# A change to a kernel

A Trainium2 kernel in raw Bass. Each change is traced through the code before it is run; then its result is given, and at the end why.

## The inputs

From the reference program:

~~~python
kernel_name = 'mk_seq_postln_d1_jaxref_r8_7190a7'
_drawn_inputs = setup_inputs
def setup_inputs(seed: int=0):
    np.random.seed(seed)
    _w = jnp.asarray
    def _L0_attn_setup():
        import jax, jax.numpy as jnp
        import numpy as np
        B, T, C, H = (2, 256, 128, 16)
        R = 32
        LORA_SCALE = 0.5
        HD = C // H
        def lora_linear(x, w, b, la, lb):
            return x @ w.T + b + LORA_SCALE * (x @ la.T @ lb.T)
        key = jax.random.key(seed)
        ks = jax.random.split(key, 8)
        std = 0.02
        return {'x': jax.random.normal(ks[0], (B, T, C), jnp.float32), 'w_attn': jax.random.normal(ks[1], (3 * C, C), jnp.float32) * std, 'b_attn': jnp.zeros((3 * C,), jnp.float32), 'la_attn': jax.random.normal(ks[2], (R, C), jnp.float32) * std, 'lb_attn': jax.random.normal(ks[3], (3 * C, R), jnp.float32) * std, 'w_proj': jax.random.normal(ks[4], (C, C), jnp.float32) * std, 'b_proj': jnp.zeros((C,), jnp.float32), 'la_proj': jax.random.normal(ks[5], (R, C), jnp.float32) * std, 'lb_proj': jax.random.normal(ks[6], (C, R), jnp.float32) * std}
    _L0_attn_in = _L0_attn_setup()
    def _L0_ffn_setup():
        import jax, jax.numpy as jnp
        import numpy as np
        NUM_EXPERTS = 8
        TOP_K = 2
        B, T, D, F = (4, 256, 128, 352)
        key = jax.random.key(seed)
        ks = jax.random.split(key, 5)
        return {'x': jax.random.normal(ks[0], (B, T, D), dtype=jnp.float32), 'router_w': jax.random.normal(ks[1], (D, NUM_EXPERTS), dtype=jnp.float32) * 0.02, 'gate_proj': jax.random.normal(ks[2], (NUM_EXPERTS, D, F), dtype=jnp.float32) * 0.02, 'up_proj': jax.random.normal(ks[3], (NUM_EXPERTS, D, F), dtype=jnp.float32) * 0.02, 'down_proj': jax.random.normal(ks[4], (NUM_EXPERTS, F, D), dtype=jnp.float32) * 0.02}
    _L0_ffn_in = _L0_ffn_setup()
    _d = {'L0_attn_x': _L0_attn_in['x'], 'L0_attn_w_attn': _L0_attn_in['w_attn'], 'L0_attn_b_attn': _L0_attn_in['b_attn'], 'L0_attn_la_attn': _L0_attn_in['la_attn'], 'L0_attn_lb_attn': _L0_attn_in['lb_attn'], 'L0_attn_w_proj': _L0_attn_in['w_proj'], 'L0_attn_b_proj': _L0_attn_in['b_proj'], 'L0_attn_la_proj': _L0_attn_in['la_proj'], 'L0_attn_lb_proj': _L0_attn_in['lb_proj'], 'L0_ffn_router_w': _L0_ffn_in['router_w'], 'L0_ffn_gate_proj': _L0_ffn_in['gate_proj'], 'L0_ffn_up_proj': _L0_ffn_in['up_proj'], 'L0_ffn_down_proj': _L0_ffn_in['down_proj']}
    _x0 = _d['L0_attn_x']
    _d['L0_attn_x'] = jax.random.normal(jax.random.fold_in(jax.random.key(seed), 1), (4, 512, 128), dtype=_x0.dtype)
    del _x0
    return _d
def setup_inputs(seed=0):
    import zlib
    import numpy as np
    out = dict(_drawn_inputs(seed))
    spreads = {'L0_attn_b_attn': (0.0, 0.398), 'L0_attn_b_proj': (0.0, 0.1)}
    factors = {'L0_attn_w_attn': 8.0,
     'L0_attn_la_attn': 8.0,
     'L0_attn_lb_attn': 8.0,
     'L0_attn_la_proj': 8.0,
     'L0_attn_lb_proj': 8.0,
     'L0_ffn_router_w': 8.0,
     'L0_ffn_gate_proj': 8.0,
     'L0_ffn_up_proj': 8.0,
     'L0_ffn_down_proj': 8.0}
    for name, (base, spread) in spreads.items():
        noise = np.random.default_rng([zlib.crc32(name.encode()), seed]).standard_normal(out[name].shape)
        drawn = base * np.exp(spread * noise) if base else spread * noise
        out[name] = jnp.asarray(drawn.astype(out[name].dtype))
    for name, factor in factors.items():
        out[name] = (out[name] * factor).astype(out[name].dtype)
    return out
~~~

## The kernel

This version passes the check below. Parts that the changes do not touch are left out, as marked.

~~~python
from contextlib import ExitStack
import math
import concourse.bass as bass
from concourse import mybir
ALU = mybir.AluOpType
ACT = mybir.ActivationFunctionType
F32 = mybir.dt.float32
BF16 = mybir.dt.bfloat16
I32 = mybir.dt.int32
U32 = mybir.dt.uint32
AX_X = mybir.AxisListType.X
P = 128
# ... lines 13 to 18 left out
):
    B, T, C = x.shape
# ... lines 21 to 24 left out
    SCALE = float(D) ** -0.5
    EPS = 1e-5
    NEG = -3.0e38
    E = router_w.shape[1]
    F = gate_proj.shape[2]
    TOKENS = B * T
    NT = TOKENS // P
    TB = T // P
    HQ = 4
# ... lines 34 to 39 left out
    HALF = P // 2
# ... lines 41 to 43 left out
    REGION = TOKENS + 2 * P
    MAX_TILES = TOKENS // P
    ET = (2 * TOKENS + E * (P - 1)) // P
    def sure_tiles(batches):
        return -(-(2 * batches * T - E * (P - 1)) // P)
# ... lines 49 to 59 stand in the diff
    chosen = chosen_scratch.rearrange("(j b p t) c -> j b p t c", j=2, b=B, p=P)
    with ExitStack() as ctx:
        def sb(name, shape, dt=F32):
            return ctx.enter_context(nc.sbuf_tensor(name, shape, dt))
        def pb(name, shape, dt=F32):
            return ctx.enter_context(nc.psum_tensor(name, shape, dt))
        def sem(name):
            return ctx.enter_context(nc.semaphore(name))
        X = sb("X", [P, NT, C])
# ... lines 69 to 82 left out
        before = sb("before", [P, P], BF16)
# ... lines 84 to 97 left out
        EARLY = 8 * T
        early = sb("early", [P, EARLY])
# ... lines 100 to 102 left out
        def reuse(*shape):
            n = 1
            for extent in shape:
                n *= extent
            flat = early[:, early_taken[0]:early_taken[0] + n]
            early_taken[0] += n
            assert early_taken[0] <= EARLY
            names = "abcd"[:len(shape)]
            return flat.rearrange(f"p ({' '.join(names)}) -> p {' '.join(names)}",
                                  **{name: extent for name, extent in zip(names[1:], shape[1:])})
# ... lines 113 to 118 left out
        MAX_ROWS = PARTS * (HQ // 2) * HB
# ... lines 120 to 126 left out
        Y = reuse(TB, C)
        yT = reuse(T)
        XR = reuse(TB, C)
        stats = sb("stats", [P, TB, 6])
        mv2 = sb("mv2", [P, B, TB, 2])
        veps2 = sb("veps2", [P, B, TB])
        rstd2 = sb("rstd2", [P, B, TB])
# ... lines 134 to 140 left out
        x1T = reuse(T)
        rows = sb("rows", [P, 2, 2, TB, ROW])
        numbers = sb("numbers", [P, 2, NT], I32)
# ... lines 144 to 158 left out
        over = reuse(E, MAX_TILES)
        counts = sb("counts", [P, PHASES, E])
# ... lines 161 to 167 left out
        euler = sb("euler", [P, TB])
        lower = sb("lower", [P, LISTS, LISTS])
        products = reuse(LISTS, LISTS)
        ends = sb("ends", [P, LISTS])
# ... lines 172 to 177 stand in the diff
        expert_of = sb("expert_of", [P, ET], I32)
        row_of = sb("row_of", [P, ET], I32)
        fill_f = sb("fill_f", [P, E])
        fill_row = sb("fill_row", [P, E], I32)
        region_f = sb("region_f", [P, E])
        fill = sb("fill", [P, 2, ROW])
# ... lines 184 to 188 left out
        early_parts, late_parts = parts_in(early[:, 0:2 * PARTS * T]), parts_in(down_flat[:, 0:2 * PARTS * T])
# ... lines 190 to 203 left out
        xg, ys = old_stacks(Qs, ET, ROW), old_stacks(Ks, ET, C)
        back_halves = [stack[:, QPB * (B - 1):G].rearrange("p g c t -> p (g c t)").bitcast(F32)
                       .rearrange("p (b j t c) -> p b j t c", b=B // 2, j=2, t=TB) for stack in (Qs, Ks)]
        def back(b, j, t0=0, t1=TB):
            return back_halves[b % 2][:, b // 2, j, t0:t1]
# ... lines 209 to 214 stand in the diff
        x_loaded = [sem(f"x_loaded{b}") for b in range(B)]
        consts_ready, ident_ready, ident0, mask_ready = sem("consts_ready"), sem("ident_ready"), sem("ident0"), sem("mask_ready")
        ones_ready, masks_loaded = sem("ones_ready"), sem("masks_loaded")
# ... lines 218 to 237 left out
        xb_ready, lists_ready = sem("xb_ready"), sem("lists_ready")
        fT_full, fT_out, proj_full = sem("fT_full"), sem("fT_out"), sem("proj_full")
        dchain = sem("dchain")
        stats_ready, veps_ready, rstd_ready = sem("stats_ready"), sem("veps_ready"), sem("rstd_ready")
# ... lines 242 to 248 left out
        tables_ready = [sem(f"tables_ready{p}") for p in range(PHASES)]
        counted = sem("counted")
        experts_loaded = sem("experts_loaded")
        xg_loaded = [sem(f"xg_loaded{i}") for i in range(RING)]
        xgT_full, xgT_ready = sem("xgT_full"), sem("xgT_ready")
        gate_full, gu_full, silu_done, h_ready = sem("gate_full"), sem("gu_full"), sem("silu_done"), sem("h_ready")
        weights_ready, y_full, ys_ready = sem("weights_ready"), sem("y_full"), sem("ys_ready")
# ... lines 256 to 262 stand in the diff
        NU = len(S_UNITS)
        MASKED_FROM = G - 2
        def q_slot(g, u):
# ... lines 266 to 268 left out
        def s_view(n, i, at):
            return slot[n][:, :].rearrange("p (c k) -> p c k", c=2)[:, :, at:at + (i + 1) * HALF]
        def t_view(u, n):
            kb, _, heads = T_UNITS[u]
            return slot[n][:, :].rearrange("p (a c k) -> p a c k", a=2, k=[512, 512, 256, 128][kb])[:, :, 0:heads // 2, 0:PW[kb]]
        def p_view(par, kb):
            return Pt[:, par, POFF[kb]:POFF[kb] + HQ * PW[kb]].rearrange("p (h q) -> p h q", h=HQ)
        def number_column(b, j):
            return rows[:, b % 2, j, :, C:C + 1].rearrange("p t a -> p (t a)").bitcast(I32)
# ... lines 278 to 299 left out
        def free_rows(a):
            return slice(HALF * a + PRODUCTS, HALF * a + PRODUCTS + BLOCK * PARTS, BLOCK)
        def clear_stacks(eng, b):
            for stack in (Qs, Ks):
                last = eng.memset(stack[:, QPB * b:QPB * (b + 1)].rearrange("p g c t -> p (g c t)").bitcast(I32), 0)
            last.then_inc(cleared[b], 1)
        FIRST_RESULTS = 6
        def expert_steps(step):
            for s in range(ET + 1):
# ... lines 309 to 311 left out
        def _(sp):
            sp.dma_start(X[:, 0:TB, :], x_tiles[:, 0:TB, :]).then_inc(x_loaded[0], 16)
# ... lines 314 to 316 left out
            for b in range(1, B):
                sp.dma_start(X[:, b * TB:(b + 1) * TB, :], x_tiles[:, b * TB:(b + 1) * TB, :]).then_inc(x_loaded[b], 16)
# ... lines 319 to 365 left out
            for g in range(6, G):
                store_maxrows(g)
                if g == 6 + E // 2:
# ... lines 369 to 374 stand in the diff
                ring = j % RING
                at = first_row(j)
                if j >= RING:
                    sp.wait_ge(xg_loaded[ring], 16 * (j // RING))
                sp.dma_start(xg[:, j, :], rows_scratch[bass.ds(at, P), :]).then_inc(xg_loaded[ring], 16)
# ... lines 380 to 383 left out
            for j in range(TILES_FROM[1]):
# ... lines 385 to 387 left out
            for j in range(TILES_FROM[1], TILES_FROM[2] - E // 2):
                load_rows(j)
            sp.wait_ge(fills_ready, 1)
            for e in range(E):
                if e % 2 == 0:
                    load_rows(TILES_FROM[2] - E // 2 + e // 2)
                at = sp.value_load(fill_row[0:1, e:e + 1], min_val=e * REGION, max_val=e * REGION + TOKENS)
                sp.dma_start(rows_scratch[bass.ds(at, 2 * P), :].rearrange("(p a) c -> p (a c)", a=2),
                             fill[:, :, :].rearrange("p a c -> p (a c)")).then_inc(filled, 16)
# ... lines 397 to 399 left out
            for j in range(TILES_FROM[2], ET):
                load_rows(j)
            for j in range(OLD_TILES - RING, OLD_TILES):
                sp.wait_ge(y_scattered[j % RING], 16 * (j // RING + 1))
            for b in range(B - 1):
# ... lines 405 to 420 stand in the diff
            pool.dma_start(RW[:, :], router_w).then_inc(rw_loaded, 16)
            pool.memset(identf[:, :], 0.0).then_inc(ident0, 1)
            pool.memset(pick[:, :], 0.0).then_inc(ident0, 1)
            pool.memset(tri[:, :], 0.0).then_inc(ident0, 1)
            pool.wait_ge(ident0, 3)
            pool.affine_select(out=identf[:, :], in_=identf[:, :], compare_op=ALU.not_equal, fill=1.0,
                               base=0, pattern=[[-1, P]], channel_multiplier=1).then_inc(ident_ready, 1)
            middle = pick[:, HALF:2 * HALF]
            pool.affine_select(out=middle, in_=middle, compare_op=ALU.not_equal, fill=1.0,
                               base=0, pattern=[[-1, HALF]], channel_multiplier=1).then_inc(ident0, 1)
            pool.wait_ge(ident0, 4)
            pool.affine_select(out=middle, in_=middle, compare_op=ALU.not_equal, fill=1.0,
                               base=-HALF, pattern=[[-1, HALF]], channel_multiplier=1).then_inc(consts_ready, 1)
            upper = tri[0:HALF, :]
            pool.affine_select(out=upper, in_=upper, compare_op=ALU.is_ge, fill=NEG,
                               base=0, pattern=[[-1, P]], channel_multiplier=1).then_inc(mask_ready, 1)
            pool.wait_ge(ident_ready, 1)
            pool.tensor_copy(identb[:, :], identf[:, :]).then_inc(consts_ready, 1)
            for h in range(2):
                other = slice(HALF * (1 - h), HALF * (2 - h))
# ... lines 441 to 445 left out
            pool.affine_select(out=upper, in_=upper, compare_op=ALU.is_ge, fill=NEG,
                               base=-HALF, pattern=[[1, P]], channel_multiplier=-1).then_inc(mask_ready, 1)
            pool.memset(ones_rows[:, :].bitcast(I32), ONE_ONE).then_inc(ones_ready, 1)
# ... lines 449 to 464 left out
            pool.affine_select(out=before[:, :], in_=onesb[:, :], compare_op=ALU.is_gt, fill=0.0,
                               base=0, pattern=[[1, P]], channel_multiplier=-1)
            pool.iota(lanes[:, :, :], pattern=[[0, TB], [1, E]], base=0, channel_multiplier=0,
                      allow_small_or_imprecise_dtypes=True)
            pool.iota(numbers[:, :, :].rearrange("p j (b t) -> p j b t", b=B), pattern=[[TOKENS, 2], [T, B], [1, TB]], base=0,
                      channel_multiplier=TB)
# ... lines 471 to 476 stand in the diff
            pool.memset(lower[:, :, :], 1.0).then_inc(ident0, 1)
            pool.wait_ge(ident0, 7)
            pool.affine_select(out=lower[:, :, :], in_=lower[:, :, :], compare_op=ALU.is_ge, fill=0.0,
                               base=0, pattern=[[1, LISTS], [-1, LISTS]], channel_multiplier=0)
            pool.memset(fill[:, :, :], 0.0).then_inc(ident0, 1)
            pool.wait_ge(ident0, 8)
            pool.memset(fill[:, :, C:C + 1].bitcast(I32), NO_ROW).then_inc(lists_ready, 1)
# ... lines 484 to 487 left out
            def add_bias(b):
                pool.wait_ge(xT_full, b + 1)
                for t in range(b * TB, (b + 1) * TB):
                    last = pool.tensor_tensor(X[:, t, :], X[:, t, :], bp_rows[:, :], ALU.add)
                last.then_inc(xb_ready, 1)
            def value_bias(b):
                pool.wait_ge(values_out, b + 1)
                for t in range(TB):
                    last = pool.tensor_tensor(V9[:, QPB * b:QPB * (b + 1), t, :, 0:D],
                                              values[:, b, t * C:(t + 1) * C].rearrange("p (i h d) -> p i h d", i=QPB, h=HQ),
                                              bv_rows[:, :].rearrange("p (i h d) -> p i h d", i=QPB, h=HQ), ALU.add)
                last.then_inc(v_out, 1)
            def late_rests(n):
                b, s = 2 + n // 2, n % 2
                pool.wait_ge(qk_out, n + 1)
                pool.tensor_tensor(qk[:, b - 2, s, :], qk[:, b - 2, s, :], parts[b][:, s, 0, :], ALU.subtract).then_inc(late_rest, 1)
            def split_max(g):
# ... lines 505 to 512 left out
                pool.tensor_tensor(r, m, p[0], ALU.subtract).then_inc(mchain, 1)
# ... lines 514 to 516 left out
                pool.tensor_tensor(p[2], r, p[1], ALU.subtract).then_inc(mparts_ready, 1)
            def select(g, kb):
                pool.wait_ge(exp_done, NU * g + [2, 4, 5, 6][kb])
                v = p_view(g % 2, kb)[:, :, 0:P]
                pool.affine_select(out=v, in_=v, compare_op=ALU.is_ge, fill=0.0, base=0,
                                   pattern=[[0, HQ], [1, P]], channel_multiplier=-1).then_inc(selected, 1)
            def inverse_deviation(b):
                pool.wait_ge(stats_ready, b + 1)
                pool.tensor_scalar(veps[:, :], mv[:, :, 1], EPS, None, ALU.add).then_inc(veps_ready, 1)
                pool.wait_ge(veps_ready, b + 1)
                pool.tensor_tensor(rstd[:, :], veps[:, :], minus_half[:, :], ALU.pow).then_inc(rstd_ready, 1)
            def number_rows(b):
# ... lines 529 to 534 left out
                pool.tensor_copy(X[:, b * TB:(b + 1) * TB, :], rows[:, b % 2, 0, :, 0:C]).then_inc(numbered, 1)
# ... lines 536 to 543 left out
            def gates(b):
                first, second = (rows[:, b % 2, j, :, C + 1] for j in range(2))
# ... lines 546 to 551 left out
                pool.tensor_scalar(gap[:, :], egap[:, :], 1.0, None, ALU.add).then_inc(gate_chain, 1)
# ... lines 553 to 555 left out
                pool.tensor_tensor(second, first, egap[:, :], ALU.mult).then_inc(gates_done, 1)
# ... lines 557 to 647 left out
            pool.wait_ge(exp_done, NU * G)
            scatter_rows(B - 2, 3)
            for tile in range(4):
                pool.wait_ge(gate_full, tile + 1)
# ... lines 652 to 657 stand in the diff
                pool.indirect_dma_start(chosen_scratch, bass.IndirectOffsetOnAxis(xg[:, j, C:C + 1].bitcast(U32), 0),
                                        ys[:, j, :], None, bounds_check=2 * TOKENS - 1,
                                        oob_is_err=False).then_inc(y_scattered[ring], 16)
            inverse_deviation(B - 1)
# ... lines 662 to 669 left out
            scatter_rows(B - 1, 1)
            at = FIRST_RESULTS + 2
            for n, rows_ in ((0, (2,)), (1, (3, 4)), (2, (5,)), (3, (6, 7))):
                pool.wait_ge(ys_ready, at + n)
# ... lines 674 to 693 stand in the diff
        @block.scalar
        def _(act):
            act.dma_start(LB[:, 3, :], lb_proj).then_inc(lb_loaded, 16)
            for s in range(2):
# ... lines 698 to 727 left out
            copy_high(0, 0, slot[0][:, 0:T])
            copy_high(0, 1, slot[0][:, T:2 * T])
            copy_high(1, 0, slot[2][:, 0:T])
            copy_high(1, 1, slot[2][:, T:2 * T])
            copy_values(0, slot[1][:, T:2 * T])
            copy_values(1, slot[1][:, 0:T])
# ... lines 734 to 816 left out
            def silu(s):
# ... lines 818 to 821 left out
                act.activation(sg[:, two, :], slot[two][:, 0:NFC * P], ACT.Silu).then_inc(silu_done, 1)
            def weigh(j):
                act.wait_ge(y_full, j + 1)
                act.activation(ys[:, j, :], pvo[:, 0:C], ACT.Copy, scale=xg[:, j, C + 1:C + 2]).then_inc(ys_ready, 1)
            def expert_step(s):
                if s == 6:
                    copy_scores(B - 1)
                if s < ET:
# ... lines 830 to 835 left out
                    copy_x1(B - 1)
                if s >= 1:
                    weigh(s - 1)
# ... lines 839 to 856 stand in the diff
            def link(instruction):
                instruction.then_inc(dchain, 1)
                chain[0] += 1
                dve.wait_ge(dchain, chain[0])
# ... lines 861 to 864 left out
            dve.tensor_scalar(lbT[:, :, :].rearrange("r j p -> r (j p)"), slot[1][0:LORA_R, 0:T], LORA_SCALE, None,
                              ALU.mult).then_inc(weights_out, 1)
            dve.wait_ge(weights_full, 2)
            for j in range(2):
                for _, _, n0, n1 in PIECES:
                    last = dve.tensor_copy(WTf[:, j, n0:n1].rearrange("p (a d g) -> p a d g", a=2, d=D),
                                           slot[2][:, j * C + n0:j * C + n1].rearrange("p (g a d) -> p a d g", a=2, d=D))
            last.then_inc(first_weights, 1)
            for j in range(2):
                dve.tensor_copy(WT[:, j, :].rearrange("p (a d g) -> p a d g", a=2, d=D),
                                slot[2][:, j * C:(j + 1) * C].rearrange("p (g a d) -> p a d g", a=2, d=D))
            dve.tensor_copy(WT[:, 2, :], slot[2][:, 2 * C:3 * C]).then_inc(weights_out, 1)
            def split(b, s, out):
                high, mid, low = (parts[b][:, s, e, :] for e in range(PARTS))
                dve.wait_ge(high_out[s], b + 1)
                dve.scalar_tensor_tensor(out=out, in0=slot[2 * b][:, s * T:(s + 1) * T], scalar=(bqk if b else bqkf)[:, s:s + 1], in1=high,
                                         op0=ALU.add, op1=ALU.subtract).then_inc(split_rest, 1)
# ... lines 882 to 884 left out
                dve.tensor_tensor(low, out, mid, ALU.subtract).then_inc(low_out[s], 1)
# ... lines 886 to 888 left out
            def late_lows(n):
                b, s = 2 + n // 2, n % 2
                dve.wait_ge(late_mid, n + 1)
                dve.tensor_tensor(parts[b][:, s, 2, :], qk[:, b - 2, s, :], parts[b][:, s, 1, :], ALU.subtract).then_inc(low_out[s], 1)
            def row_max(g, u):
# ... lines 894 to 896 left out
                for i, at in S_UNITS[u]:
                    last = dve.tensor_reduce(negm[:, g % 2, :, i], s_view(q_slot(g, u), i, at), AX_X, ALU.max, negate=True)
                last.then_inc(max_done, 1)
            def normalize(g):
# ... lines 901 to 905 left out
                dve.tensor_tensor(Y[:, :, i * HQ * D:(i + 1) * HQ * D].rearrange("p t (h d) -> p t h d", h=HQ), v[:, :, :, 0:D],
                                  rl[:, :, :].rearrange("p t (h a) -> p t h a", a=1).broadcast_to([P, TB, HQ, D]),
                                  ALU.mult).then_inc(y_done, 1)
            def statistics(src, mean_variance, t0=0, t1=TB):
                for t in range(t0, t1):
                    last = dve.bn_stats(stats[:, t, :], src[:, t, :])
                link(last)
                for t in range(t0, t1):
                    last = dve.bn_aggr(mean_variance[:, t, :], stats[:, t, :])
                last.then_inc(stats_ready, 1)
            def residual(b):
                dve.wait_ge(xb_ready, b + 1)
                dve.wait_ge(proj_full, b + 1)
                dve.tensor_tensor(XR[:, :, :].rearrange("p t c -> p (t c)"), bank(b),
                                  X[:, b * TB:(b + 1) * TB, :].rearrange("p t c -> p (t c)"), ALU.add).then_inc(residual_done, 1)
            def deviations(b):
                dve.wait_ge(residual_done, b + 1)
                statistics(XR, mv)
            def shift_mean(b):
                dve.wait_ge(rstd_ready, b + 1)
                dve.scalar_tensor_tensor(out=shift1[:, :], in0=mv[:, :, 0], scalar=-1.0, in1=rstd[:, :],
                                         op0=ALU.mult, op1=ALU.mult).then_inc(shift1_ready, 1)
            def choose_two(b):
# ... lines 929 to 931 left out
                link(last)
                for t in range(TB):
                    last = dve.max_index(topi[:, t, :], top[:, t, :], sc[:, t, :])
                dve.tensor_tensor(gap[:, :], top[:, :, 1], top[:, :, 0], ALU.subtract).then_inc(gap_ready, 1)
                link(last)
            def mark_chosen(b):
                link(dve.tensor_copy(topf[:, :, :].rearrange("p j t -> p t j"), topi[:, :, 0:2]))
                for j in range(2):
                    last = dve.tensor_tensor(hot[:, j], lanes[:, :, :],
                                             topf[:, j, :].rearrange("p (t a) -> p t a", a=1).broadcast_to([P, TB, E]), ALU.is_equal)
                link(last)
                link(dve.tensor_tensor(hots[:, :, :], hot[:, 0], hot[:, 1], ALU.add))
                with nc.allow_low_precision(reason="counts up to four are exact in bf16"):
                    dve.tensor_reduce(hot_sum[:, :], hots[:, :, :].rearrange("p t e -> p e t"), AX_X, ALU.add).then_inc(hot_ready, 1)
# ... lines 946 to 948 left out
            def rank_rows(b):
# ... lines 950 to 952 left out
                for j in range(2):
                    last = dve.tensor_tensor(ranks[:, j], hot[:, j], bank(b)[:, 0:TB * E].rearrange("p (t e) -> p t e", e=E), ALU.mult)
                last.then_inc(prefix_read, 1)
            def place_rows(b):
                dve.wait_ge(prefix_read, b + 1)
                link(dve.tensor_reduce(rank[:, :, :], ranks[:, :, :, :], AX_X, ALU.add))
                dve.tensor_tensor(carry[:, :], carry[:, :], hot_sum[:, :], ALU.add)
                if b >= 2:
                    dve.wait_ge(scattered[b - 2], 2 * TB * 16)
                dve.scalar_tensor_tensor(out=place[:, b % 2], in0=topf[:, :, :], scalar=float(REGION), in1=rank[:, :, :],
                                         op0=ALU.mult, op1=ALU.add).then_inc(place_ready, 1)
            def whole_tiles(out, p, rounding):
                link(dve.scalar_tensor_tensor(out=over[:, :, :], in0=steps16[:, :, :], scalar=float(rounding),
                                              in1=counts[:, p].rearrange("p (e a) -> p e a", a=1).broadcast_to([P, E, MAX_TILES]),
                                              op0=ALU.add, op1=ALU.is_lt))
                return dve.tensor_reduce(out, over[:, :, :], AX_X, ALU.add)
# ... lines 969 to 985 left out
            def lists_passed(p):
# ... lines 987 to 989 left out
                link(dve.tensor_tensor(past_p, tile_no[:, 0:n, 0:1].broadcast_to([P, n, lists]), over_tiles(ends[:, 0:lists]), ALU.is_ge))
                link(dve.tensor_tensor(pastn_p, past_p, over_tiles(to_next[:, 0:lists]), ALU.mult))
            def tiles_lists(p):
                _, _, past_p, pastn_p, expert_p, first_p, _ = list_of(p)
                dve.tensor_reduce(expert_p, past_p, AX_X, ALU.add)
                link(dve.tensor_reduce(first_p, pastn_p, AX_X, ALU.add))
            def tiles_firsts(p):
                lists, n, past_p, _, expert_p, first_p, behind_p = list_of(p)
                link(dve.scalar_tensor_tensor(out=first_p, in0=tile_no[:, 0:n, 0], scalar=starts[:, 0:1], in1=first_p,
                                              op0=ALU.add, op1=ALU.subtract))
                if lists == LISTS:
                    link(dve.tensor_scalar(behind_p, first_p, -1.0, finish[:, LISTS - 1:LISTS], ALU.mult, ALU.add))
                    link(dve.tensor_tensor(behind_p, behind_p, past_p[:, :, LISTS - 1], ALU.mult))
                    link(dve.tensor_tensor(first_p, first_p, behind_p, ALU.add))
            def tiles_rows(p):
                lists, n, past_p, _, expert_p, first_p, _ = list_of(p)
                first = TILES_FROM[p]
                if lists == LISTS:
                    link(dve.scalar_tensor_tensor(out=expert_p, in0=past_p[:, :, E - 1], scalar=-float(E), in1=expert_p,
                                                  op0=ALU.mult, op1=ALU.add))
                    link(dve.tensor_scalar(expert_p, expert_p, float(E - 1), None, ALU.min))
                link(dve.tensor_scalar(first_p, first_p, float(P), None, ALU.mult))
                dve.tensor_copy(expert_of[:, first:first + n], expert_p)
                dve.scalar_tensor_tensor(out=row_of[:, first:first + n], in0=expert_p, scalar=float(REGION), in1=first_p,
                                         op0=ALU.mult, op1=ALU.add).then_inc(tables_ready[p], 1)
            def lists_stopped(p):
                n = list_of(p)[1]
                link(dve.tensor_tensor(started[:, :], ends[:, 0:E], left[:, 0:E], ALU.subtract))
                link(dve.tensor_scalar(started[:, :], started[:, :], -1.0, float(n), ALU.mult, ALU.add))
                link(dve.scalar_tensor_tensor(out=now[:, :], in0=started[:, :], scalar=0.0, in1=left[:, 0:E], op0=ALU.max, op1=ALU.min))
                link(dve.tensor_tensor(done_tiles, done_tiles, now[:, :], ALU.add))
# ... lines 1021 to 1027 left out
            def old_tiles():
                link(whole_tiles(finish[:, 0:E], PHASES - 2, 0))
                link(dve.tensor_copy(starts[:, E:LISTS], finish[:, 0:E]))
            def fills():
                link(dve.tensor_tensor(fill_f[:, :], counts[:, PHASES - 1], region_f[:, :], ALU.add))
# ... lines 1033 to 1067 left out
            dve.wait_ge(lists_ready, 1)
# ... lines 1069 to 1084 left out
            def copy_weights(j):
                if j == 0:
                    dve.wait_ge(experts_loaded, 16 * 4 * E)
                if j in TILES_FROM:
                    dve.wait_ge(tables_ready[TILES_FROM.index(j)], 1)
# ... lines 1090 to 1093 left out
            def hidden(s):
                two = s % 2
                dve.wait_ge(silu_done, s + 1)
                dve.wait_ge(gu_full, s + 1)
# ... lines 1098 to 1103 stand in the diff
                    copy_weights(s + 1)
                if s == 0:
                    normalize(G - 1)
                if s == 6:
# ... lines 1108 to 1110 left out
                if s == 9:
                    list_lengths(PHASES - 1)
                if s == 10:
                    list_ends(PHASES - 1)
                if s == 11:
                    lists_passed(PHASES - 1)
                if s == 12:
                    tiles_lists(PHASES - 1)
                if s == 13:
# ... lines 1120 to 1125 stand in the diff
                    residual(B - 1)
                    deviations(B - 1)
                if s == 3:
                    shift_mean(B - 1)
                if s == 6:
                    mark_chosen(B - 1)
# ... lines 1132 to 1150 stand in the diff
                                         op0=ALU.mult, op1=ALU.mult).then_inc(shift_ready, 1)
# ... lines 1152 to 1170 stand in the diff
                pe.wait_ge(x_loaded[b], 16)
                if b:
                    pe.wait_ge(xT_out, b)
                for t in range(TB):
                    last = pe.transpose(misc[:, t * P:(t + 1) * P], X[:, b * TB + t, :], identf[:, :])
# ... lines 1176 to 1179 left out
            for j in range(4):
                last = pe.transpose(slot[1][0:LORA_R, j * P:(j + 1) * P], LB[:, j, :], identf[:, :])
            last.then_inc(weights_full, 1)
            pe.wait_ge(w_loaded, 16)
            for j in range(3):
                pe.matmul(slot[2][:, j * C:(j + 1) * C], WA[:, j, :], identf[:, :], start=(j == 0), stop=False, skip_group_check=True)
            pe.wait_ge(la_loaded, 16)
            pe.wait_ge(weights_out, 1)
            pe.matmul(slot[2][:, 0:3 * C], LA[:, 0, :], lbT[:, 0:3, :].rearrange("r j p -> r (j p)"), start=False, stop=True,
                      skip_group_check=True).then_inc(weights_full, 1)
# ... lines 1190 to 1198 left out
            project_qk(0, 0, slot[0][:, 0:T])
            project_qk(0, 1, slot[0][:, T:2 * T])
            pe.wait_ge(weights_out, 2)
            pe.wait_ge(xT_out, 2)
            project_qk(1, 0, slot[2][:, 0:T])
            project_qk(1, 1, slot[2][:, T:2 * T])
            project_values(0, slot[1][:, T:2 * T])
            project_values(1, slot[1][:, 0:T])
            transpose_x(2)
            pe.wait_ge(late_loaded, 16 * LATE_DMAS)
            pe.matmul(pvo[:, 0:C], WP[:, :], identf[:, :], start=True, stop=False, skip_group_check=True)
            pe.matmul(pvo[:, 0:C], LA[:, 1, :], lbT[:, 3, :], start=False, stop=True, skip_group_check=True).then_inc(weights_full, 1)
            def half(tile, a):
# ... lines 1212 to 1216 left out
            def scores_q(g, u):
                for n, (i, at) in enumerate(S_UNITS[u]):
                    v = s_view(q_slot(g, u), i, at)
                    for a, c, h in QUARTERS:
                        pe.matmul(v[HALF * h:HALF * (h + 1), c, i * HALF:(i + 1) * HALF], half(pick, a)[:, HALF:2 * HALF], half(tri, a)[:, 0:HALF],
                                  start=(n == 0), stop=False, skip_group_check=True)
                for i, at in S_UNITS[u]:
                    v = s_view(q_slot(g, u), i, at)
                    for a, c, h in QUARTERS:
                        last = pe.matmul(v[HALF * h:HALF * (h + 1), c, :], half(Qs, a)[:, g, c, i * HALF:(i + 1) * HALF],
                                         half(Ks, a)[:, g, c, 0:(i + 1) * HALF], start=False, stop=True, skip_group_check=True)
                last.then_inc(scores_for_max, 1)
            def scores_k(g, u):
# ... lines 1230 to 1232 left out
                if masked:
                    for a in range(2):
                        dst, picked, mask = mask_piece(v[:, a, :, 0:P], half(pick, a)[:, 0:P], half(tri_after, a))
                        pe.matmul(dst, picked, mask, start=True, stop=False, skip_group_check=True)
                    for a in range(2):
                        dst, picked, mask = mask_piece(v[:, a, :, 0:HALF], half(pick, a)[:, HALF:3 * HALF], half(tri_after, a)[:, HALF:P])
                        pe.matmul(dst, picked, mask, start=False, stop=False, skip_group_check=True)
                for c in range(heads // 2):
                    for a in range(2):
                        row = HALF * a
                        last = pe.matmul(v[:, a, c, :], Ks[row:row + HALF, g, h0 // 2 + c, kb * P:(kb + 1) * P],
                                         Qs[row:row + HALF, g, h0 // 2 + c, kb * P:T], start=not masked, stop=True,
                                         skip_group_check=masked)
                last.then_inc(scores_for_exp, 1)
            def transpose_max(g):
                pe.wait_ge(mparts_ready, g + 1)
                first, second = (mparts[:, g % 2, MAX_ROWS * c:MAX_ROWS * (c + 1)] for c in range(2))
                pe.matmul(misc[0:MAX_ROWS, 0:P], first, identb[:, :], start=True, stop=False, skip_group_check=True)
                pe.matmul(misc[0:MAX_ROWS, 0:P], second, swap[:, :], start=False, stop=True, skip_group_check=True).then_inc(mT_full, 1)
# ... lines 1252 to 1290 left out
            def count_before(b):
# ... lines 1292 to 1300 left out
                pe.matmul(bank(b)[:, TB * E:TB * E + E], onesb[:, :], hot_sum[:, :], start=False, stop=True,
                          skip_group_check=True).then_inc(prefix_full, 1)
# ... lines 1303 to 1463 left out
            for g in range(G - 2):
# ... lines 1465 to 1472 left out
                if g == 4:
                    pe.wait_ge(lists_ready, 1)
# ... lines 1475 to 1477 left out
            def transpose_rows(j):
                ring = j % RING
                pe.wait_ge(xg_loaded[ring], 16 * (j // RING + 1))
                if j >= 1:
                    pe.wait_ge(xgT_ready, j)
                pe.transpose(misc[:, 0:P], xg[:, j, 0:C], identf[:, :]).then_inc(xgT_full, 1)
            def gate_up(s):
# ... lines 1485 to 1489 left out
                for w, full in enumerate((gate_full, gu_full)):
                    for k, (f0, fn) in enumerate(FC):
                        last = pe.matmul(slot[two][0:fn, w * T + k * P:w * T + (k + 1) * P], GU_now[:, two, w, f0:f0 + fn], xgT[:, two, :],
                                         start=True, stop=True)
                    last.then_inc(full, 1)
            def down(j, e):
                pe.wait_ge(h_ready, j + 1)
                if j >= 1:
                    pe.wait_ge(ys_ready, j)
                for k, (f0, fn) in enumerate(FC):
# ... lines 1500 to 1505 stand in the diff
            def expert_step(s):
                if s + 1 == TILES_FROM[1]:
                    pe.wait_ge(tables_ready[1], 1)
                if s == 0:
                    experts[0] = expert_number(0)
                if s + 1 < ET:
                    transpose_rows(s + 1)
                if s < ET:
# ... lines 1514 to 1523 left out
                if s + 1 < ET:
                    if s + 1 == TILES_FROM[2]:
                        pe.wait_ge(tables_ready[2], 1)
# ... lines 1527 to 1532 stand in the diff
                    route(B - 1)
            pe.wait_ge(experts_loaded, 16 * 4 * E)
            weighted_values(G - 1, 1)
            pe.wait_ge(tables_ready[0], 1)
            pe.wait_ge(y_done, G - 1)
            transpose_rows(0)
# ... lines 1539 to 1544 stand in the diff
_OUTS = [((4, 512, 128), 'float32')]
def kernel(**inputs):
    import numpy as _np
    import concourse.bacc as _bacc
# ... lines 1549 to 1565 left out
~~~

## The check

Each version is built for the chip and then run in the instruction-level simulator with its race detector on. The run must end, and the outputs must be finite and agree with the reference within bounds. A version can fail by a data race, a semaphore race, a deadlock, NaN or inf, wrong values, a read of memory that it has not written, or a refusal by the build. The simulator fills memory that was never written with NaN and refuses most reads of bytes that still belong to an earlier tile.

## Change 1, to the kernel above

~~~diff
--- before.py
+++ after.py
@@ -49,11 +49,14 @@
     TILES_FROM = (0, sure_tiles(B - 2), sure_tiles(B - 1), ET)
     PHASES = len(TILES_FROM) - 1
     OLD_TILES = (2 * (B - 1) * T + E * (P - 1)) // P
+    ADDED = 3
+    FIRST_ADDED = ET - ADDED
     LISTS = 2 * E
     ROW = C + 2
     NO_ROW = 1 << 20
     ONE_ONE = 0x3F803F80
     RING = 8
+    assert FIRST_ADDED >= OLD_TILES
     assert (T, C, TB, QPB) == (512, P, 4, 4) and PRODUCTS < BLOCK and PARTS <= D
     x_tiles = x.rearrange("b (t p) c -> p (b t) c", p=P)
     out_tiles = out.rearrange("b (t p) c -> p (b t) c", p=P)
@@ -172,6 +175,10 @@
         tile_no = sb("tile_no", [P, ET, 1])
         past = reuse((ET - TILES_FROM[PHASES - 1]) * LISTS)
         pastn = reuse((ET - TILES_FROM[PHASES - 1]) * LISTS)
+        token_no = reuse(T)
+        targets = early[:, 0:ADDED * T].rearrange("p (n t) -> p n t", n=ADDED)
+        target = sb("target", [P, ADDED])
+        second = sb("second", [P, ADDED])
         expert_f = sb("expert_f", [P, ET])
         first_f = sb("first_f", [P, ET])
         behind = sb("behind", [P, ET])
@@ -209,6 +216,9 @@
         slot = [pb(f"slot{i}", [P, 2 * T]) for i in range(3)]
         pvo = pb("pvo", [P, T])
         misc = pb("misc", [P, T])
+        def added_bank(t0, t1):
+            at = t0 // (TB // 2) * T
+            return slot[2][:, at + t0 % (TB // 2) * C:at + (t0 % (TB // 2) + t1 - t0) * C]
         def bank(b):
             return misc[:, :] if b < B - 1 else slot[2][:, T:2 * T]
         lb_loaded, w_loaded, la_loaded, late_loaded, bqk_loaded = sem("lb_loaded"), sem("w_loaded"), sem("la_loaded"), sem("late_loaded"), sem("bqk_loaded")
@@ -256,7 +266,8 @@
         y_scattered = [sem(f"y_scattered{i}") for i in range(RING)]
         back_loaded = [sem(f"back_loaded{i}") for i in range(B)]
         shift_ready, norm2, last_half, out_stored = sem("shift_ready"), sem("norm2"), sem("last_half"), sem("out_stored")
-        rows_done, late_back = sem("rows_done"), sem("late_back")
+        results_cleared, targets_ready, added_full = sem("results_cleared"), sem("targets_ready"), sem("added_full")
+        shared_adds = sem("shared_adds")
         gate_chain, gates_done = sem("gate_chain"), sem("gates_done")
         S_UNITS = [((7, 0),), ((6, 0),), ((5, 0),), ((4, 0),), ((3, 0), (2, T // 2)), ((1, 0), (0, T // 2))]
         T_UNITS = [(0, 0, 2), (0, 2, 2), (1, 0, 2), (1, 2, 2), (2, 0, 4), (3, 0, 4)]
@@ -369,6 +380,11 @@
                     sp.wait_ge(stacks_loaded[3], 16 * STACK_DMAS)
                 if g < 6 + E:
                     load_expert(g - 6)
+                if g == 6 + E:
+                    sp.wait_ge(lists_ready, 1)
+                    for j in range(2):
+                        for t in range(0, TB, 2):
+                            sp.dma_start(chosen[j, B - 1, :, t:t + 2], fill[:, :, 0:C]).then_inc(results_cleared, 16)
             def first_row(j):
                 return sp.value_load(row_of[0:1, bass.ds(j, 1)], min_val=0, max_val=E * REGION - P)
             def load_rows(j):
@@ -405,16 +421,16 @@
                 for j in range(2):
                     sp.dma_start(back(b, j), chosen[j, b]).then_inc(back_loaded[b], 16)
             for r in range(RING):
-                sp.wait_ge(y_scattered[r], 16 * len(range(r, ET, RING)))
-            sp.sem_inc(rows_done, 1)
+                sp.wait_ge(y_scattered[r], 16 * len(range(r, FIRST_ADDED, RING)))
             for j in range(2):
-                sp.dma_start(back(B - 1, j, 0, TB // 2), chosen[j, B - 1, :, 0:TB // 2]).then_inc(back_loaded[B - 1], 16)
-            for b in range(B - 1):
+                sp.dma_start(back(B - 1, j), chosen[j, B - 1]).then_inc(back_loaded[B - 1], 16)
+            for b in range(B - 2):
                 sp.wait_ge(norm2, b + 1)
                 sp.dma_start(out_tiles[:, b * TB:(b + 1) * TB, :], X[:, b * TB:(b + 1) * TB, :]).then_inc(out_stored, 16)
-            half = slice((B - 1) * TB, (B - 1) * TB + TB // 2)
-            sp.wait_ge(norm2, B)
-            sp.dma_start(out_tiles[:, half, :], X[:, half, :]).then_inc(out_stored, 16)
+            for n in range(2):
+                half = slice((B - 1) * TB + n * TB // 2, (B - 1) * TB + (n + 1) * TB // 2)
+                sp.wait_ge(last_half, n + 1)
+                sp.dma_start(out_tiles[:, half, :], X[:, half, :]).then_inc(out_stored, 16)
             sp.wait_ge(out_stored, 16 * (B + 1))
         @block.gpsimd
         def _(pool):
@@ -471,6 +487,8 @@
             pool.iota(steps16[:, :, :], pattern=[[0, E], [P, MAX_TILES]], base=0, channel_multiplier=0,
                       allow_small_or_imprecise_dtypes=True)
             pool.iota(tile_no[:, :, :], pattern=[[1, ET], [0, 1]], base=0, channel_multiplier=0,
+                      allow_small_or_imprecise_dtypes=True)
+            pool.iota(token_no[:, :], pattern=[[1, TB], [TB, P]], base=(B - 1) * T, channel_multiplier=0,
                       allow_small_or_imprecise_dtypes=True)
             pool.iota(region_f[:, :], pattern=[[REGION, E]], base=0, channel_multiplier=0,
                       allow_small_or_imprecise_dtypes=True)
@@ -652,6 +670,8 @@
                 scatter_rows(B - 2, 4 + tile)
             def scatter_results(j):
                 ring = j % RING
+                if j == TILES_FROM[PHASES - 1]:
+                    pool.wait_ge(results_cleared, 16 * 2 * (TB // 2))
                 pool.wait_ge(ys_ready, j + 1)
                 if j >= RING:
                     pool.wait_ge(y_scattered[ring], 16 * (j // RING))
@@ -674,20 +694,31 @@
                 for r in rows_:
                     scatter_rows(B - 1, r)
             scattered_results = FIRST_RESULTS
-            for n in range(at + 4, ET + 1):
+            for n in range(at + 4, FIRST_ADDED + 1):
                 pool.wait_ge(ys_ready, n)
                 for _ in range(2 if n % 3 == 0 else 1):
                     if scattered_results < n:
                         scatter_results(scattered_results)
                         scattered_results += 1
-            for j in range(scattered_results, ET):
+            for j in range(scattered_results, FIRST_ADDED):
                 scatter_results(j)
             def last_deviation(n, b, t0, t1):
                 pool.wait_ge(stats_ready, B + n + 1)
                 pool.tensor_scalar(veps2[:, b, t0:t1], mv2[:, b, t0:t1, 1], EPS, None, ALU.add).then_inc(veps_ready, 1)
                 pool.wait_ge(veps_ready, B + n + 1)
                 pool.tensor_tensor(rstd2[:, b, t0:t1], veps2[:, b, t0:t1], minus_half[:, t0:t1], ALU.pow).then_inc(rstd_ready, 1)
-            for b in range(B - 1):
+            def add_result(b, j):
+                if j == 0:
+                    pool.wait_ge(back_loaded[b], 32)
+                else:
+                    pool.wait_ge(shared_adds, 2)
+                tiles = X[:, b * TB:(b + 1) * TB, :]
+                pool.tensor_tensor(tiles, tiles, back(b, j), ALU.add).then_inc(shared_adds, 1)
+            add_result(B - 3, 0)
+            add_result(B - 2, 0)
+            last_deviation(0, 0, 0, TB)
+            add_result(B - 2, 1)
+            for b in range(1, B - 1):
                 last_deviation(b, b, 0, TB)
             last_deviation(B - 1, B - 1, 0, TB // 2)
             last_deviation(B, B - 1, TB // 2, TB)
@@ -839,18 +870,15 @@
             expert_steps(expert_step)
             def normed2(b):
                 act.wait_ge(shift_ready, b + 1)
-                for t in range(TB if b < B - 1 else TB // 2):
+                for t in range(TB):
                     tile = X[:, b * TB + t, :]
                     last = act.activation(tile, tile, ACT.Identity, bias=shift2[:, b, t:t + 1], scale=rstd2[:, b, t:t + 1])
                 last.then_inc(norm2, 1)
-            act.wait_ge(rows_done, 1)
-            for j in range(2):
-                act.dma_start(back(B - 1, j, TB // 2, TB), chosen[j, B - 1, :, TB // 2:TB]).then_inc(late_back, 16)
-            for b in range(B):
+            for b in range(B - 1):
                 normed2(b)
-            half = slice(B * TB - TB // 2, B * TB)
-            act.wait_ge(last_half, 1)
-            act.dma_start(out_tiles[:, half, :], X[:, half, :]).then_inc(out_stored, 16)
+            third = slice((B - 2) * TB, (B - 1) * TB)
+            act.wait_ge(norm2, B - 1)
+            act.dma_start(out_tiles[:, third, :], X[:, third, :]).then_inc(out_stored, 16)
         @block.vector
         def _(dve):
             chain = [0]
@@ -1098,6 +1126,14 @@
                 if s >= 2:
                     dve.wait_ge(y_full, s - 1)
                 dve.tensor_tensor(hid[:, two, :], slot[two][:, T:T + NFC * P], sg[:, two, :], ALU.mult).then_inc(h_ready, 1)
+            def tell_targets():
+                for j in range(FIRST_ADDED, ET):
+                    dve.wait_ge(xg_loaded[j % RING], 16 * (j // RING + 1))
+                link(dve.tensor_copy(target[:, :], xg[:, FIRST_ADDED:ET, C:C + 1].rearrange("p n a -> p (n a)").bitcast(I32)))
+                link(dve.tensor_scalar(second[:, :], target[:, :], float(TOKENS), -float(TOKENS), ALU.is_ge, ALU.mult))
+                link(dve.tensor_tensor(target[:, :], target[:, :], second[:, :], ALU.add))
+            def mark_targets(n):
+                dve.tensor_scalar(targets[:, n, :], token_no[:, :], target[:, n:n + 1], None, ALU.is_equal).then_inc(targets_ready, 1)
             def expert_step(s):
                 if s + 1 < ET:
                     copy_xT(s + 1)
@@ -1120,6 +1156,10 @@
                     tiles_firsts(PHASES - 1)
                 if s == 14:
                     tiles_rows(PHASES - 1)
+                if s == FIRST_ADDED - 3:
+                    tell_targets()
+                if 0 <= s - (FIRST_ADDED - 2) < ADDED:
+                    mark_targets(s - (FIRST_ADDED - 2))
                 if s < ET:
                     hidden(s)
                 if s == 2:
@@ -1132,19 +1172,22 @@
                 if s == 7:
                     rank_rows(B - 1)
                     place_rows(B - 1)
-            def add_results(b, t0, t1):
-                for j in range(2):
-                    tiles = X[:, b * TB + t0:b * TB + t1, :]
-                    link(dve.tensor_tensor(tiles, tiles, back(b, j, t0, t1), ALU.add))
-            def add_old(b):
-                dve.wait_ge(back_loaded[b], 32)
-                add_results(b, 0, TB)
-                statistics(X[:, b * TB:(b + 1) * TB, :], mv2[:, b])
-            def add_last(semaphore, t0, t1):
-                b = B - 1
-                dve.wait_ge(semaphore, 32)
-                add_results(b, t0, t1)
+            def add_result(b, j):
+                tiles = X[:, b * TB:(b + 1) * TB, :]
+                link(dve.tensor_tensor(tiles, tiles, back(b, j), ALU.add))
+            def last_statistics(b, t0=0, t1=TB):
                 statistics(X[:, b * TB:(b + 1) * TB, :], mv2[:, b], t0, t1)
+            def add_last(n, t0, t1):
+                dve.wait_ge(added_full, n + 1)
+                tiles = X[:, (B - 1) * TB + t0:(B - 1) * TB + t1, :].rearrange("p t c -> p (t c)")
+                link(dve.tensor_tensor(tiles, added_bank(t0, t1), tiles, ALU.add))
+                last_statistics(B - 1, t0, t1)
+            def normed_half(n, t0, t1):
+                dve.wait_ge(rstd_ready, 2 * B + n)
+                for t in range(t0, t1):
+                    tile = X[:, (B - 1) * TB + t, :]
+                    last = dve.tensor_scalar(tile, tile, mv2[:, B - 1, t, 0:1], rstd2[:, B - 1, t:t + 1], ALU.subtract, ALU.mult)
+                last.then_inc(last_half, 1)
             def shift(b, t1=TB):
                 dve.wait_ge(rstd_ready, B + b + 1)
                 dve.scalar_tensor_tensor(out=shift2[:, b, 0:t1], in0=mv2[:, b, 0:t1, 0], scalar=-1.0, in1=rstd2[:, b, 0:t1],
@@ -1152,19 +1195,26 @@
             copy_weights(0)
             copy_xT(0)
             expert_steps(expert_step)
-            for b in range(B - 1):
-                add_old(b)
-                if b:
-                    shift(b - 1)
-            add_last(back_loaded[B - 1], 0, TB // 2)
-            shift(B - 2)
-            add_last(late_back, TB // 2, TB)
-            shift(B - 1, TB // 2)
-            dve.wait_ge(rstd_ready, 2 * B + 1)
-            for t in range(TB // 2, TB):
-                tile = X[:, (B - 1) * TB + t, :]
-                last = dve.tensor_scalar(tile, tile, mv2[:, B - 1, t, 0:1], rstd2[:, B - 1, t:t + 1], ALU.subtract, ALU.mult)
-            last.then_inc(last_half, 1)
+            dve.wait_ge(back_loaded[0], 32)
+            for j in range(2):
+                add_result(0, j)
+            last_statistics(0)
+            dve.wait_ge(shared_adds, 1)
+            add_result(1, 1)
+            last_statistics(1)
+            dve.wait_ge(shared_adds, 3)
+            dve.wait_ge(stats_ready, B + 2)
+            last_statistics(2)
+            shift(0)
+            dve.wait_ge(back_loaded[B - 1], 32)
+            for j in range(2):
+                add_result(B - 1, j)
+            shift(1)
+            add_last(0, 0, TB // 2)
+            shift(2)
+            add_last(1, TB // 2, TB)
+            normed_half(0, 0, TB // 2)
+            normed_half(1, TB // 2, TB)
         @block.tensor
         def _(pe):
             def transpose_x(b):
@@ -1500,6 +1550,14 @@
                     last = pe.matmul(pvo[:, 0:C], hid[0:fn, j % 2, k * P:(k + 1) * P], DW[0:fn, bass.ds(e, 1), k, :].rearrange("p e c -> p (e c)"),
                                      start=(k == 0), stop=(k == NFC - 1))
                 last.then_inc(y_full, 1)
+            def add_to_tokens(n):
+                pe.wait_ge(targets_ready, n + 1)
+                pe.wait_ge(ys_ready, FIRST_ADDED + n + 1)
+                for t in range(TB):
+                    last = pe.matmul(added_bank(t, t + 1), targets[:, n, t * P:(t + 1) * P], ys[:, FIRST_ADDED + n, :],
+                                     start=(n == 0 and t % 2 == 0), stop=(n == ADDED - 1), skip_group_check=True)
+                    if n == ADDED - 1 and t % 2 == 1:
+                        last.then_inc(added_full, 1)
             def expert_number(j):
                 return pe.value_load(expert_of[0:1, bass.ds(j, 1)], min_val=0, max_val=E - 1)
             experts = {}
@@ -1527,6 +1585,8 @@
                     experts[s + 1] = expert_number(s + 1)
                 if s >= 1:
                     down(s - 1, experts[s - 1])
+                if s >= FIRST_ADDED + 2:
+                    add_to_tokens(s - FIRST_ADDED - 2)
                 if s == 1:
                     transpose_y(B - 1)
                 if s == 5:
@@ -1539,6 +1599,7 @@
             weighted_values(G - 1, 2)
             weighted_values(G - 1, 3)
             expert_steps(expert_step)
+            add_to_tokens(ADDED - 1)
 _INS = ['L0_attn_x', 'L0_attn_w_attn', 'L0_attn_b_attn', 'L0_attn_la_attn', 'L0_attn_lb_attn', 'L0_attn_w_proj',
         'L0_attn_b_proj', 'L0_attn_la_proj', 'L0_attn_lb_proj', 'L0_ffn_router_w', 'L0_ffn_gate_proj',
         'L0_ffn_up_proj', 'L0_ffn_down_proj']
~~~

### Trace

**Step 1. The diff in order.**
- Constants: `ADDED = 3`, `FIRST_ADDED = ET - ADDED`, and an assert.
- SBUF: `token_no = reuse(T)`, `targets` on `early[:, 0:3T]`, plus `target` and `second`.
- PSUM: `added_bank` in `slot[2]`.
- Semaphores: `rows_done` and `late_back` go. `results_cleared`, `targets_ready`, `added_full`, `shared_adds` come.
- SP: four clears of `chosen[j, B-1]`, a shorter scatter wait, whole back loads, new output stores.
- Pool: an iota into `token_no`, a wait before tile `TILES_FROM[2]`, scatters stop at `FIRST_ADDED`, and `add_result`.
- Act: `normed2` for B-1 batches, and the third batch's store.
- DVE: `tell_targets`, `mark_targets`, a new tail.
- PE: `add_to_tokens`.

**Step 2. Numbers.** B=4, T=512, E=8, TOKENS=2048. ET = (4096+1016)//128 = 39. `TILES_FROM` = (0, 9, 17, 39), OLD_TILES = 4088//128 = 31, FIRST_ADDED = 36. The assert 36 >= 31 holds, so tiles 36 to 38 carry only rows of batch 3.

**Step 3. Are the omitted scatters replaced by defined bytes?** The clears are 2 × 2 DMAs of [128, 2, 128], each +16, total 64. Pool waits `16 * 2 * (TB // 2)` = 64 at j=17. The first 17 tiles hold batches 0 to 2 by `sure_tiles(3)`. `fill` is read after `lists_ready`, which follows `wait_ge(ident0, 8)`. The DRAM side is ordered by the full count.

**Step 4. Scatter counts.** Pool scatters 0 to 35; its loop waits `ys_ready` 12 to 36. SP waits `16 * len(range(r, 36, 8))`: 80 for rings 0 to 3, 64 for 4 to 7. These match what is issued.

**Step 5. Do the target numbers match?** `numbers` gives j·2048 + b·512 + t + 4p. `token_no` column t·128+p gives 1536 + t + 4p. A second-choice row subtracts 2048 through `is_ge`, `mult`. NO_ROW becomes 1046528 and matches nothing; all are exact in fp32. `tell_targets` at s=33 waits rings 4, 5, 6 for 16·5 = 80, their final values. Those loads depend on the tables made at s=14, so no cycle appears.

**Step 6. PE adds.** s=38 gives n=0, s=39 gives n=1, and n=2 follows the loop. `targets_ready` comes at s=34, 35, 36; `ys_ready` is awaited at 37, 38, 39. lhsT is [rows, tokens], rhs is [rows, C], so out is [tokens, C]. Banks: t=0,1 at columns 0:256, t=2,3 at 512:768. `start` at t=0 and t=2 of n=0 clears the bits of each 2 KiB bank; t=1 and 3 find clear bits and overwrite, as the Trainium skill's PSUM page states. Later n accumulate. `added_full` is 1 after t=1 and 2 after t=3; DVE reads the first bank while PE writes the other. Earlier users of `slot[2]` end near s=7, and `gate_up` uses only slots 0 and 1.

**Step 7. Shared adds.** Pool: batch 1 j=0 gives 1, batch 2 j=0 gives 2, then `last_deviation(0)` needs `stats_ready` 5, then batch 2 j=1 gives 3. DVE finishes batch 0 statistics first, waits 1, adds batch 1 j=1, waits 3, and waits `stats_ready` B+2 before rewriting `stats`. There is no cycle, and each X batch is passed by a wait.

**Step 8. Tail counts.** `rstd_ready` is 4 before, then 5 to 9. `shift(0..2)` waits 5, 6, 7; `normed_half` waits 8 and 9. Stores: SP 2+2, act 1, total 5 = B+1. Each removed semaphore's waits were removed with it.

**Step 9. Is `targets` dead space?** It covers `early[:, 0:1536]`, written from s=34. The printed `Y`, `yT`, `XR` finish by s=4, and list work by s=14. If the allocator starts at zero, `token_no` lies after at least 512·4 + 128 + 256 + 352·2 = 3136 elements, so `targets` does not cover it.

**Step 10. Does `token_no` live in space that is free when written?** The other constants with printed declarations, `lower`, `before`, `tile_no`, `region_f`, have their own `sb`. `token_no` comes from `reuse`, inside `early`, and must survive from the pool's setup until s=36. The iota is issued before `lists_ready`, with no printed wait on the first projections. `early` is the scratch of that opening phase: `early_parts` takes `early[:, 0:2 * PARTS * T]`. With PARTS=3 (high, mid, low) that is 0:3072 of 4096. The extent of `token_no` begins at or past 3136, so `early_parts` itself misses it.

**Step 11. What holds `early[:, 3072:4096]` early on?** `EARLY = 8 * T` leaves exactly 2T after the parts. `split(b, s, out)` needs an fp32 scratch `out` of T for each s, written by DVE and read for mid and low. Two such buffers fill 2T exactly. The call sites and that view are in omitted lines, so this is an inference from sizes. If it holds, DVE's write of `out` waits on `high_out`, which no printed line ties to the pool's iota; DVE's own printed `lists_ready` wait comes well after the `split` definition. The two engines would then write the same bytes unordered, and a split that lands later would also destroy the constant. No printed line closes this.

**Step 12. Space of `early`.** Old printed reuses total 3136, plus 512 gives 3648 of 4096. Hidden reuses may add up to 448 before the assert fires. The total cannot be formed.

**Step 13. Weighing.** Counts, PSUM flags, target arithmetic and the tail close. The one open place is `token_no = reuse(T)`, a long-lived constant written at setup in memory that belongs to the opening phase. The forecast is an unordered pair of writes there, found before any wrong value; a pass remains possible if the last 2T of `early` is idle or the omitted pool lines wait for the splits.

Verdict before the run: it fails with a data race (chance of passing: 42 in 100).

### Result

The version passed the check. It also gave the right result on a Trainium2 chip.

## Why change 1 passed

A near version failed with a data race:

~~~text
PsumBankConflict: PSUM bank conflict (core 0): DVE READ(slot2) and the earlier PE WRITE(slot2) both use PSUM bank 4, partitions 0-31, and nothing orders them: the earlier instruction is PE instruction #2224 and engine DVE is only synchronized with PE instructions through #2222.
Prior Instruction I-8051 :  PE Matmult out=[dt.float32@slot2_set+384:[[1024, 128], [1, 128]]] in=[dt.float32@Ks_set+4864:[[8192, 128], [1, 128]], dt.float32@early_set+1408:[[4096, 128], [1, 128]]] start_tensor_calc=False stop_tensor_calc=True tile_size=(128, 128) tile_position=(0, 0)  update:S[added_full]++1
[cut]
~~~

From that version to this one:

~~~diff
--- before.py
+++ after.py
@@ -217,5 +217,7 @@
         pvo = pb("pvo", [P, T])
         misc = pb("misc", [P, T])
-        added_bank = slot[2][:, 0:T]
+        def added_bank(t0, t1):
+            at = t0 // (TB // 2) * T
+            return slot[2][:, at + t0 % (TB // 2) * C:at + (t0 % (TB // 2) + t1 - t0) * C]
         def bank(b):
             return misc[:, :] if b < B - 1 else slot[2][:, T:2 * T]
@@ -1179,5 +1181,5 @@
                 dve.wait_ge(added_full, n + 1)
                 tiles = X[:, (B - 1) * TB + t0:(B - 1) * TB + t1, :].rearrange("p t c -> p (t c)")
-                link(dve.tensor_tensor(tiles, added_bank[:, t0 * C:t1 * C], tiles, ALU.add))
+                link(dve.tensor_tensor(tiles, added_bank(t0, t1), tiles, ALU.add))
                 last_statistics(B - 1, t0, t1)
             def normed_half(n, t0, t1):
@@ -1553,6 +1555,6 @@
                 pe.wait_ge(ys_ready, FIRST_ADDED + n + 1)
                 for t in range(TB):
-                    last = pe.matmul(added_bank[:, t * C:(t + 1) * C], targets[:, n, t * P:(t + 1) * P], ys[:, FIRST_ADDED + n, :],
-                                     start=(n == 0 and t == 0), stop=(n == ADDED - 1), skip_group_check=True)
+                    last = pe.matmul(added_bank(t, t + 1), targets[:, n, t * P:(t + 1) * P], ys[:, FIRST_ADDED + n, :],
+                                     start=(n == 0 and t % 2 == 0), stop=(n == ADDED - 1), skip_group_check=True)
                     if n == ADDED - 1 and t % 2 == 1:
                         last.then_inc(added_full, 1)
~~~

PE is still adding the last tile's rows to the later half of batch 3 while DVE reads the earlier half. After `if n == ADDED - 1 and t % 2 == 1:`, the first increment of `added_full` covers only t=0 and t=1, so the halves need separate banks. The passing line `at = t0 // (TB // 2) * T` puts t=0,1 at columns 0:256 of `slot2` and t=2,3 at 512:768, 2 KiB apart.

The near version used `added_bank = slot[2][:, 0:T]`, one bank for all four. Its message names the PE write at `slot2_set+384`, with `Ks_set+4864` (38 × 128, tile 38) and `early_set+1408` (2 × 512 + 384): n=2, t=3. DVE was synchronized only through #2222, likely t=1, and #2224 was t=3. The columns differ but the bank is the same. The message gives this rule, and the Trainium skill's PSUM page says that such a pair collides on the chip as well.

The split needs a second `start`. `start=(n == 0 and t % 2 == 0)` clears each bank's bits once, before its first product. t=1 and t=3 then overwrite, and n=1,2 accumulate. DVE's second read follows the second increment, after PE's last write.

The trace in hindsight. Step 11 went wrong. From `EARLY = 8 * T` and the `out` argument of `split` it inferred that two fp32 scratch buffers fill the last 2T of `early`. Nothing printed places `out` there; the fit of sizes was the only support. The printed code ties `early` in the opening phase to `early[:, 0:2 * PARTS * T]`, which is 0:3072, and step 10 had already found that `token_no` starts at or past 3136. The evidence therefore showed no overlap, and step 11 turned the absence of a closing line into a race. Step 13 then ranked that guess above a change whose other counts, but for the space of `early` in step 12, had closed. The passing run reports no such race.

Step 6 was right and reached the deciding place: two banks, one clear for each, and an increment after each half. It closed it in a clause and never asked what one shared bank would do, so step 13 did not name it as the riskiest access. The recounted numbers hold: 39 and 36 tiles, scatter waits of 80 and 64, `rstd_ready` 5 to 9, five stores.

To carry over. When a change lets one engine read part of a PSUM result while PE still writes the rest, compute the bank of each part, not just its columns; and where accumulation groups open at once share a bank and quadrant, check that only the first product issued there has `start`.
